# A change to a kernel

A Trainium2 kernel in raw Bass. Each change is traced through the code before it is run; then its result is given, and at the end why.

## The inputs

The reference program's inputs, by name, type and shape:

~~~text
x: float32 [4, 512, 256]
cond_1024: float32 [4, 256]
L0_cond_ln1_w: float32 [256]
L0_cond_ln1_b: float32 [256]
L0_cond_ln2_w: float32 [256]
L0_cond_ln2_b: float32 [256]
L0_cond_gamma_qkv: float32 [768]
L0_cond_gamma_attn_out: float32 [256]
L0_cond_w_qkv: float32 [256, 768]
L0_cond_b_qkv: float32 [768]
L0_cond_w_proj: float32 [256, 256]
L0_cond_b_proj: float32 [256]
L0_cond_w_fc1: float32 [256, 1024]
L0_cond_b_fc1: float32 [1024]
L0_cond_w_fc2: float32 [1024, 256]
L0_cond_b_fc2: float32 [256]
L0_cond_w_ada: float32 [256, 1536]
L0_cond_b_ada: float32 [1536]
L0_cond_gamma1: float32 [256]
L0_cond_gamma2: float32 [256]
~~~

## The kernel

This version passes the check below. Parts that the changes do not touch are left out, as marked.

~~~python
from contextlib import ExitStack
import concourse.bass as bass
from concourse import mybir
F32 = mybir.dt.float32
F32R = mybir.dt.float32r
I32 = mybir.dt.int32
ALU = mybir.AluOpType
ACT = mybir.ActivationFunctionType
AX = mybir.AxisListType
P = 128
B, N, C, H = 4, 512, 256, 16
D = C // H
MLP = 4 * C
KT = C // P
TT = N // P
NT = B * TT
G = 4
GH = H // G
FN = MLP // P
HALF = N // 2
STEPS = B * G * TT
RING = 3
EPS = 1e-6
GELU_CUBIC = 0.044715
GELU_SCALE = 0.7978845608028654
RSQRT_SEED = 1597463007.0
QROWS, MROWS = 3 * D, 2
COLS = {}
for _name, _n in (("qk_b", 4), ("qk_g", 4), ("ln1_w", 2), ("ln1_b", 2), ("ln2_w", 2), ("ln2_b", 2),
                  ("fc1_b", FN), ("ada_b", 12), ("cond", 2 * B)):
    COLS[_name] = (sum(n for _, n in COLS.values()), _n)
NCOLS = sum(n for _, n in COLS.values())
ROW_BV, ROW_GV, ROW_BP, ROW_B2 = range(4)
TROW_G1, TROW_GO, TROW_G2, TROW_AMSA, TROW_AMLP = range(5)
SH_MSA, SC_MSA, G_MSA, SH_MLP, SC_MLP, G_MLP = range(6)
ITEMS = ("stats", "recip")
MATMULS = {"qk": 3 * KT, "v": 3 * KT, "proj": 3 * KT, "fc1": 6 * KT, "fc2": 3 * FN}
PARTS = {"qk": 2, "v": 1, "proj": 1, "fc1": 2, "fc2": 6}
WEIGHT = {"qk": 0.64, "v": 0.64, "proj": 0.64, "fc1": 0.64, "fc2": 0.43, "max": 0.21, "turn1": 0.43,
          "turn2": 0.43, "maxrow": 0.43, "gate": 0.9, "ada": 0.9, "stats": 0.0, "recip": 0.0}
def make_plan():
    plan, fills = [], []
    counts = {}
    def count(*key):
        counts[key] = counts.get(key, 0) + 1
        return counts[key]
    def do(kind, *args):
        plan.append((kind, args))
    def fill(kind, *args, lo="pool", part=0, parts=1):
        if parts > 1:
            m = MATMULS[kind]
            do("part", kind, args, len(fills), m * part // parts, m * (part + 1) // parts)
            if part < parts - 1:
                return None
        eng = "act" if kind in ("turn1", "turn2", "qk", "maxrow", "fc1") else "dve"
        f = {"kind": kind, "args": args, "n": len(fills), "slot": len(fills) % RING,
             "eng": eng, "count": count("took", eng), "parted": parts > 1}
        if kind in ("turn1", "turn2", "qk"):
            f["split"] = count("split") - 1
            f["lo"], f["lo_count"] = lo, count("lo", lo)
        if kind == "fc1":
            f["gelu"] = count("gelu") - 1
        fills.append(f)
        plan.append(("fill", (f,)))
        return f
    def maxes(n):
        b, g = divmod(n, G)
        return [("max", b, g, j, t) for t in range(TT) for j in range(GH)]
    def stats(m, b):
        for t in range(TT):
            do("stats", m, b, t)
    def norm_tokens(m, b, eng="pool"):
        do("ln", {"m": m, "b": b, "n": count("ln") - 1, "eng": eng, "count": count("ln", eng)})
    def normalise(b, T, c, eng="pool"):
        do("normalise", {"b": b, "T": T, "c": c, "eng": eng, "count": count("normalise", eng),
                         "n": count("normalise") - 1})
    do("setup")
    stats(0, 0)
    norm_tokens(0, 0, "dve")
    fill("ada", 0)
    fill("turn1", 0, 0)
    fill("turn1", 0, 1, lo="dve")
    do("wq_lo")
    do("lo", fills[-1])
    fill("qk", 0, 0, 0)
    fill("qk", 0, 1, 0, lo="dve")
    do("lo", fills[-1])
    do("qk_rows", 0, 0)
    do("silu_wide")
    for t in range(TT):
        fill("v", 0, t)
    do("v_place", 0)
    fill("qk", 0, 0, 1)
    fill("qk", 0, 1, 1)
    do("qk_rows", 0, 1)
    stats(0, 1)
    norm_tokens(0, 1)
    gates = [("gate", b, m) for b in range(B) for m in range(2)]
    for _ in range(2):
        fill(*gates.pop(0))
    for k, m in enumerate(maxes(0)):
        fill(*m)
        if k % 3 == 2 and k < 12:
            fill(*gates.pop(0))
    fill("maxrow", 0, 0)
    late = []
    def trail(whole=0):
        for x in late:
            while x["stages"]:
                kind = x["stages"].pop(0)
                if kind:
                    do(kind, x["fill"])
                if x["fill"]["gelu"] >= whole:
                    break
        late[:] = [x for x in late if x["stages"]]
    def place(part, parts, kind, *args):
        if kind in ITEMS:
            do(kind, *args)
            return
        if part == 0:
            done = counts.get(("gelu",), 0)
            trail(done if kind == "fc2" else done - 1 if kind == "fc1" else 0)
        f = fill(kind, *args, part=part, parts=parts)
        if f and kind == "fc1":
            late.append({"fill": f, "stages": [None, "gelu_b", None, "gelu_c", None, "gelu_d"]})
    for s in range(STEPS):
        b, i = divmod(s, G * TT)
        n, kt = divmod(s, TT)
        own, after = [], []
        nxt = maxes(n + 1) if n + 1 < B * G else []
        lot = nxt[(0, 6, 11, 16)[kt]:(6, 11, 16, 16)[kt]]
        if kt == 3 and nxt:
            own.append(("maxrow",) + divmod(n + 1, G))
        nb, pb = b + 1, b - 1
        if nb < B:
            own += {0: [("turn1", nb, 0), ("turn1", nb, 1)],
                    1: [("qk", nb, 0, 0), ("qk", nb, 1, 0)],
                    2: [("v", nb, 0), ("v", nb, 1)],
                    4: [("v", nb, 2), ("v", nb, 3)],
                    15: [("qk", nb, 0, 1), ("qk", nb, 1, 1)]}.get(i, [])
            if i == 3:
                after.append(("residual1", nb))
            if i == 7:
                after.append(("qk_rows", nb, 0))
            if nb + 1 < B:
                if i == 11:
                    own += [("stats", 0, nb + 1, t) for t in range(TT)]
                if i == 12:
                    norm_tokens(0, nb + 1)
        if b == 0:
            if i == 1:
                own += [gates.pop(0), gates.pop(0)]
            if i == 2:
                own += [("ada", 1)]
                after.append(("residual1", 0))
            if i in (5, 6, 7, 8, 9):
                after.append(("weights", i - 5))
        if pb >= 0:
            own += {3: [x for t in range(TT) for x in (("proj", pb, t), ("stats", 1, pb, t))],
                    5: [("turn2", pb, 0), ("turn2", pb, 1)],
                    6: [("fc1", pb, 0, 0)],
                    7: [("fc1", pb, 0, 1), ("fc1", pb, 0, 2)],
                    8: [("fc1", pb, 0, 3)],
                    9: [("fc2", pb, 0)],
                    10: [("fc2", pb, 1), ("fc1", pb, 1, 0)],
                    11: [("fc1", pb, 1, 1), ("fc1", pb, 1, 2)],
                    12: [("fc1", pb, 1, 3)],
                    13: [("fc2", pb, 2)],
                    14: [("fc2", pb, 3)]}.get(i, [])
            if i == 4:
                norm_tokens(1, pb)
            if i == 6:
                after.append(("residual2", pb))
            if i == 1:
                own = [("recip", pb, 1, 0)] + own + [("recip", pb, 1, 1)]
        if i in (13, 14):
            own.append(("recip", b, 0, i - 13))
        def weight(x):
            return WEIGHT[x[0]] * PARTS.get(x[0], 1)
        share = sum(map(weight, own)) / (len(lot) + 1)
        mixed, ahead = [], 0.0
        for x in lot:
            mixed.append(x)
            ahead += share
            while own and ahead >= weight(own[0]) / 2:
                ahead -= weight(own[0])
                mixed.append(own.pop(0))
        mixed += own
        pieces = [(k, PARTS.get(x[0], 1)) + x for x in mixed for k in range(PARTS.get(x[0], 1))]
        total = sum(WEIGHT[x[2]] for x in pieces)
        done, cut = 0.0, [0, 0, len(pieces)]
        for k, x in enumerate(pieces):
            done += WEIGHT[x[2]]
            for third in range(2):
                if done <= total * (third + 1) / 3 + 0.1:
                    cut[third] = k + 1
        do("scores", s, 0)
        for x in pieces[:cut[0]]:
            place(*x)
        do("scores", s, 1)
        for x in pieces[cut[0]:cut[1]]:
            place(*x)
        if s >= 1:
            do("values", s - 1)
            if i == 0:
                do("v_place", b)
            if s % TT == 0:
                do("attn_out", n - 1)
        for x in pieces[cut[1]:]:
            place(*x)
        if b >= 1 and i in (1, 2):
            normalise(pb, 1, i - 1)
        if i in (14, 15):
            normalise(b, 0, i - 14)
        if i == 0 and b >= 1:
            do("qk_rows", b, 1)
        for x in after:
            do(*x)
    last = B - 1
    trail()
    do("values", STEPS - 1)
    do("attn_out", B * G - 1)
    for c in range(2):
        do("recip", last, 1, c)
        normalise(last, 1, c, "dve")
        for t in range(2 * c, 2 * c + 2):
            fill("proj", last, t)
            do("stats", 1, last, t)
    norm_tokens(1, last, "dve")
    fill("turn2", last, 0)
    fill("turn2", last, 1, lo="dve")
    do("lo", fills[-1])
    do("residual2", last)
    for half in range(2):
        lots = [fill("fc1", last, half, 0)]
        for k in range(1, 4):
            do("gelu_b", lots[-1])
            lots.append(fill("fc1", last, half, k))
            do("gelu_c", lots[-2])
            do("gelu_d", lots[-2])
# ... lines 241 to 246 left out
def block_program(nc, x, cols, rows, trows, w_qkv, w_proj, w_fc1, w_fc2, w_ada, out):
    plan, fills = make_plan()
    def find(kind, *args):
        for f in fills:
            if f["kind"] == kind and f["args"] == args:
                return f
        raise KeyError((kind, args))
    with ExitStack() as ctx:
        def sb(name, shape, dt=F32):
            return ctx.enter_context(nc.sbuf_tensor(name, shape, dt))
        def sem(name):
            return ctx.enter_context(nc.semaphore(name))
        X = sb("X", [P, NT, C])
# ... lines 260 to 263 left out
        QA = sb("QA", [P, H // 2, N], F32R)
        KA = sb("KA", [P, H // 2, N], F32R)
        QK = sb("QK", [P, 2, 2, N], F32R)
        PB = sb("PB", [P, 2, GH, N])
        VA = sb("VA", [P, TT, H, 2 * D])
        HT = sb("HT", [P, 2, KT, N], F32R)
        AH = sb("AH", [P, 2, KT, N], F32R)
        FULL = sb("FULL", [P, 2, N])
        NRM = sb("NRM", [P, TT, C])
        OS = sb("OS", [P, N])
        OC = sb("OC", [P, KT, N])
        LC = sb("LC", [P, KT, N])
        RW = sb("RW", [P, 4, C])
        GATE = sb("GATE", [P, B, 2, C])
        GB = sb("GB", [P, C])
        XV = sb("XV", [P, 2, 2, 2, HALF])
        XG, VG = XV[:, 0, :, :, :], XV[:, 1, :, :, :]
        XV_flat = XV[:, :, :, :, :].rearrange("p a q e n -> p (a q e n)")
        TR = XV_flat[:, 0:5 * C].rearrange("p (r c) -> p r c", r=5)
        w_praw = XV_flat[:, 5 * C:7 * C].rearrange("p (k c) -> p k c", k=KT)
        VT = sb("VT", [P, TT, C])
        PT = sb("PT", [P, C])
        ident = sb("ident", [P, P])
        MR = sb("MR", [2 * GH, N], F32R)
        nm = sb("nm", [P, TT, GH])
        ms = sb("ms", [P, TT, 2 * GH], F32R)
        PC = sb("PC", [P, NCOLS])
# ... lines 291 to 295 left out
        LA = sb("LA", [P, 2, KT, B])
        LB = sb("LB", [P, 2, KT, B])
# ... lines 298 to 304 left out
        with nc.sbuf_tensor("w_adaraw", [P, KT, 6 * C], F32) as w_adaraw:
            pass
        with nc.sbuf_tensor("w_1raw", [P, KT, MLP], F32) as w_1raw, \
                nc.sbuf_tensor("w_2raw", [P, FN, C], F32) as w_2raw:
            pass
        U = sb("U", [P, 2, FN, HALF], F32R)
        silu_wide = OC[:, :, :].rearrange("p k n -> p (k n)").rearrange("p (k b m) -> p k b m", k=KT, b=B)
        w_qraw = PB[:, 1, :, :].rearrange("p j n -> p (j n)")[:, 0:KT * 3 * C].rearrange("p (k n) -> p k n", k=KT)
        ST = [ctx.enter_context(nc.psum_tensor(f"ST{i}", [P, 2, N], F32)) for i in range(2)]
        SM = [ctx.enter_context(nc.psum_tensor(f"SM{i}", [P, N], F32)) for i in range(RING)]
        O = ctx.enter_context(nc.psum_tensor("O", [P, N], F32))
# ... lines 316 to 323 left out
        wq_hi, wq_split = sem("wq_hi"), sem("wq_split")
# ... lines 325 to 338 left out
        recip, attn_hi = sem("recip"), sem("attn_hi")
# ... lines 340 to 346 left out
        def col(name, i, n=1):
            return PC[:, COLS[name][0] + i:COLS[name][0] + i + n]
        def half_rows(h):
            return 64 * (h % 2)
        def weight_parts(i):
            if i == 0:
                return w_praw[:, :, :], wp_h[:, :, :], wp_l[:, :, :]
            if i in (1, 2):
                return w_1raw[:, i - 1, :], w1_h[:, i - 1, :], w1_l[:, i - 1, :]
            k = slice((i - 3) * FN // 2, (i - 2) * FN // 2)
            return w_2raw[:, k, :], w2_h[:, k, :], w2_l[:, k, :]
        def split_tile(f):
            if f["kind"] == "qk":
                return [QK[:, f["args"][1], i, :] for i in range(2)]
            t = HT if f["kind"] == "turn1" else AH
            return [t[:, i, f["args"][1], :] for i in range(2)]
        def divide(e, x):
            T, cs = x["T"], slice(x["c"] * HALF, (x["c"] + 1) * HALF)
            e.wait_ge(recip, x["n"] + 1)
            e.tensor_tensor(OC[:, T, cs], OC[:, T, cs], LC[:, T, cs], ALU.mult).then_inc(attn_full[x["eng"]], 1)
            e.wait_ge(attn_hi, x["n"] + 1)
            e.wait_ge(attn_full[x["eng"]], x["count"])
            e.tensor_tensor(AH[:, 1, T, cs], OC[:, T, cs], AH[:, 0, T, cs].bitcast(F32),
                            ALU.subtract).then_inc(attn_split[x["eng"]], 1)
        def newton(e, link):
            for _ in range(3):
                link(e.tensor_tensor(rt[:, :], rs[:, :], rs[:, :], ALU.mult))
                link(e.tensor_tensor(rt[:, :], rt[:, :], ve[:, :], ALU.mult))
                link(e.tensor_scalar(rt[:, :], rt[:, :], -0.5, 1.5, ALU.mult, ALU.add))
                link(e.tensor_tensor(rs[:, :], rs[:, :], rt[:, :], ALU.mult))
            link(e.tensor_tensor(nmr[:, :], mv[:, :, 0], rs[:, :], ALU.mult))
            link(e.tensor_scalar(nmr[:, :], nmr[:, :], -1.0, 0.0, ALU.mult, ALU.add))
        def write_normed(e, x):
            if x["n"] >= 1:
                old = norms[x["n"] - 1]
                e.wait_ge(filled, find(f"turn{old['m'] + 1}", old["b"], KT - 1)["n"] + 1)
            for t in range(TT):
                ins = e.tensor_scalar(NRM[:, t, :], X[:, x["b"] * TT + t, :], rs[:, t:t + 1], nmr[:, t:t + 1],
                                      ALU.mult, ALU.add)
            ins.then_inc(normed[x["eng"]], 1)
        norms = [a[0] for k, a in plan if k == "ln"]
        divisions = [a[0] for k, a in plan if k == "normalise"]
        def wait_normed(e, m, b):
            x = next(x for x in norms if (x["m"], x["b"]) == (m, b))
            e.wait_ge(normed[x["eng"]], x["count"])
        def wait_lo(e, f):
            e.wait_ge(split[f["lo"]], f["lo_count"])
        def wait_division(e, sems, upto):
            for eng in sems:
                done = [x["count"] for x in divisions[:upto] if x["eng"] == eng]
                if done:
                    e.wait_ge(sems[eng], done[-1])
        res_order = [(k, a[0]) for k, a in plan if k in ("residual1", "residual2")]
        block = ctx.enter_context(nc.Block())
        @block.sync
        def _(sp):
            for kind, a in plan:
# ... lines 404 to 428 left out
                if kind == "qk_rows":
                    b, mt = a
                    if b >= 1:
                        sp.wait_ge(scored, 2 * ((b - 1) * G * TT + (8 if mt == 0 else 16)))
                    for dst, which, parts in ((QA, 0, (0, 0, 1)), (KA, 1, (0, 1, 0))):
                        wait_lo(sp, find("qk", b, which, mt))
                        for half in range(2):
                            for blk, hl in enumerate(parts):
                                sp.dma_start(
                                    dst[64 * half + D * blk:64 * half + D * (blk + 1), 4 * mt:4 * mt + 4, :].bitcast(F32),
                                    QK[64 * half:64 * half + 64, which, hl, :].bitcast(F32)).then_inc(qk_in[mt], 16)
                if kind == "fill" and a[0]["kind"] == "maxrow":
                    b, g = a[0]["args"]
                    sp.wait_ge(rel["act"], a[0]["count"])
                    for half in range(2):
                        sp.dma_start(QA[64 * half + QROWS:64 * half + QROWS + MROWS, 2 * g:2 * g + 2, :].bitcast(F32),
                                     MR[4 * half:4 * half + 4, :].bitcast(F32)).then_inc(mrow_in[g % 2], 16)
                if kind == "attn_out":
# ... lines 447 to 449 left out
                    if n == 0:
                        sp.wait_ge(filled, find("gate", B - 1, 1)["n"] + 1)
                    if g in (0, 2) and b >= 1:
                        last_use = (b - 1) * 4 + (4 if g else 2)
                        wait_division(sp, attn_split, last_use)
                        wait_division(sp, attn_full, last_use)
                    part = slice(64 * (g % 2), 64 * (g % 2) + 64)
                    sp.dma_start(OC[part, g // 2, :], OS[0:P:2, :]).then_inc(o_in, 16)
                    sp.dma_start(LC[part, g // 2, :], OS[1:P:2, :]).then_inc(o_in, 16)
                if kind == "fill" and a[0]["kind"] == "fc2":
                    b, t = a[0]["args"]
# ... lines 461 to 465 left out
        def _(pe):
            def products(psum, left, right, tiles, lo, hi):
                parts = ((0, 0), (1, 0), (0, 1))
                mm = None
                for k in range(tiles):
                    for i, (l, r) in enumerate(parts):
                        if lo <= 3 * k + i < hi:
                            mm = pe.matmul(psum, left(l, k), right(r, k), start=(k == 0 and i == 0),
                                           stop=(k == tiles - 1 and i == 2))
                return mm
            for kind, a in plan:
                if kind == "part" or kind == "fill" and not a[0]["parted"]:
# ... lines 478 to 483 left out
                    if number >= RING and lo == 0:
                        old = fills[number - RING]
                        pe.wait_ge(rel[old["eng"]], old["count"])
                    ps = SM[number % RING]
                    if what == "ada":
# ... lines 489 to 504 left out
                    elif what in ("turn1", "turn2"):
# ... lines 506 to 508 left out
                        for t in range(TT):
                            mm = pe.transpose(ps[:, t * P:(t + 1) * P], NRM[:, t, k * P:(k + 1) * P], ident[:, :])
                    elif what == "qk":
                        b, which, mt = args
                        pe.wait_ge(wq_split, 1)
                        for k in range(KT):
                            wait_lo(pe, find("turn1", b, k))
                        c0 = which * C + mt * P
                        mm = products(ps[:, :], lambda l, k: (wqkv_h, wqkv_l)[l][:, k, c0:c0 + P],
                                      lambda r, k: HT[:, r, k, :], KT, lo, hi)
                    elif what == "v":
                        b, t = args
                        mm = products(ps[:, 0:C], lambda l, k: HT[:, l, k, t * P:(t + 1) * P],
                                      lambda r, k: (wqkv_h, wqkv_l)[r][:, k, 2 * C:3 * C], KT, lo, hi)
                    elif what == "max":
                        b, g, j, t = args
                        h = g * GH + j
                        if (g % 2, j, t) == (0, 0, 0):
                            pe.wait_ge(qk_in[g // 2], 16 * 12 * (b + 1))
                        r = half_rows(h)
                        mm = pe.matmul(ps[:, :], QA[r:r + QROWS, h // 2, t * P:(t + 1) * P],
                                       KA[r:r + QROWS, h // 2, :], start=True, stop=True)
                    elif what == "maxrow":
                        b, g = args
                        pe.wait_ge(maxed, b * G + g + 1)
# ... lines 534 to 541 left out
                    elif what == "fc1":
                        b, half, i = args
                        for k in range(KT):
                            wait_lo(pe, find("turn2", b, k))
                        pe.wait_ge(w_split, 3)
                        for e in range(lo // (3 * KT), hi // (3 * KT)):
# ... lines 548 to 551 left out
                    elif what == "fc2":
                        b, t = args
                        pe.wait_ge(w_split, 5)
                        pe.wait_ge(u_ready, (2 * b + t // 2 + 1) * FN // 2)
                        c0 = (t % 2) * P
                        mm = products(ps[:, 0:C], lambda l, k: U[:, l, k, c0:c0 + P],
# ... lines 558 to 592 left out
        def _(act):
            for kind, a in plan:
# ... lines 595 to 599 left out
                if kind == "fill" and a[0]["eng"] == "act":
# ... lines 601 to 603 left out
                    if what in ("turn1", "turn2", "qk"):
                        if f["split"] >= 2:
                            wait_lo(act, next(x for x in fills if x.get("split") == f["split"] - 2))
                        if what == "qk":
                            b, which, mt = args
# ... lines 609 to 623 left out
                    elif what == "maxrow":
# ... lines 625 to 628 left out
                        else:
                            act.wait_ge(ones_in, 32)
                        act.activation(MR[:, :], ps[0:2 * GH, :], ACT.Copy).then_inc(rel["act"], 1)
                    elif what == "fc1":
                        b, half, i = args
# ... lines 634 to 646 left out
                if kind == "scores":
                    s, half = a
                    act.wait_ge(scored, 2 * s + half + 1)
                    if s == 1:
                        act.wait_ge(wq_split, 1)
                    if s >= 2:
                        act.wait_ge(valued, s - 1)
                    act.activation(PB[:, s % 2, 2 * half:2 * half + 2, :], ST[half][:, :, :],
                                   ACT.Exp).then_inc(exped, 1)
                if kind == "attn_out":
                    n = a[0]
                    act.wait_ge(valued, TT * (n + 1))
                    if n >= 1:
                        act.wait_ge(o_in, 32 * n)
                    act.activation(OS[:, :], O[:, :], ACT.Copy).then_inc(o_copied, 1)
                if kind == "weights":
                    i = a[0]
                    act.wait_ge((wp_in, w1_in, w1_in, w2_in, w2_in)[i], 16)
                    raw, h, _l = weight_parts(i)
                    act.activation(h, raw, ACT.Copy).then_inc(w_hi, 1)
                if kind == "normalise":
                    x = a[0]
                    b, T, cs = x["b"], x["T"], slice(x["c"] * HALF, (x["c"] + 1) * HALF)
                    act.wait_ge(attn_full[x["eng"]], x["count"])
                    if b >= 1:
                        act.wait_ge(filled, find("fc1", b - 1, 1, 3)["n"] + 1)
                    act.activation(AH[:, 0, T, cs], OC[:, T, cs], ACT.Copy).then_inc(attn_hi, 1)
        @block.vector
        def _(dve):
            done = [0]
            seen_aggr = [0]
            def link(ins):
                done[0] += 1
                ins.then_inc(dve_seq, 1)
                dve.wait_ge(dve_seq, done[0])
            def take(f):
                dve.wait_ge(filled, f["n"] + 1)
                return SM[f["slot"]]
            for kind, a in plan:
# ... lines 686 to 695 left out
                if kind == "fill" and a[0]["eng"] == "dve":
# ... lines 697 to 725 left out
                    elif what == "max":
# ... lines 727 to 733 left out
                        if (j, t) == (GH - 1, TT - 1):
                            dve.wait_ge(rel["dve"], f["count"])
                            if n >= 1:
                                dve.wait_ge(filled, find("maxrow", *divmod(n - 1, G))["n"] + 1)
                            nmv = nm[:, :, :].rearrange("p t (a l) -> p t a l", a=2)
                            msv = ms[:, :, :].rearrange("p t (a s l) -> p t a s l", a=2, s=2)
# ... lines 740 to 746 left out
                    elif what == "proj":
# ... lines 748 to 755 left out
                        dve.tensor_tensor(PT[:, :], ps[:, 0:C], GATE[:, b, 0, :], ALU.mult).then_inc(rel["dve"], 1)
                        dve.wait_ge(rel["dve"], f["count"])
                        dve.tensor_tensor(xt, PT[:, :], xt, ALU.add).then_inc(x2_ready, 1)
                    elif what == "fc2":
# ... lines 760 to 766 left out
                        dve.tensor_tensor(PT[:, :], ps[:, 0:C], GATE[:, b, 1, :], ALU.mult).then_inc(rel["dve"], 1)
                        dve.wait_ge(rel["dve"], f["count"])
                        dve.tensor_tensor(X[:, k, :], PT[:, :], X[:, k, :], ALU.add).then_inc(y_ready, 1)
                if kind == "gelu_b":
                    f = a[0]
                    q = f["gelu"]
                    dve.wait_ge(rel["act"], f["count"])
                    dve.scalar_tensor_tensor(out=VG[:, q % 2, :, :], in0=VG[:, q % 2, :, :], scalar=1.0 / GELU_CUBIC,
                                             in1=XG[:, q % 2, :, :], op0=ALU.add, op1=ALU.mult).then_inc(g_mid, 1)
                if kind == "gelu_d":
# ... lines 777 to 781 left out
                    if i == 0 and (b, half) != (0, 0):
                        b0, h0 = (b, 0) if half else (b - 1, 1)
                        dve.wait_ge(filled, find("fc2", b0, 2 * h0 + 1)["n"] + 1)
                    if q == 0:
                        dve.wait_ge(w_split, 5)
# ... lines 787 to 795 left out
                if kind == "wq_lo":
                    dve.wait_ge(wq_hi, 1)
                    dve.wait_ge(wq_in, 16)
                    dve.tensor_tensor(wqkv_l[:, :, :], w_qraw, wqkv_h[:, :, :].bitcast(F32),
                                      ALU.subtract).then_inc(wq_split, 1)
                if kind == "lo":
                    f = a[0]
                    dve.wait_ge(rel["act"], f["count"])
                    h, l = split_tile(f)
                    dve.tensor_tensor(l, FULL[:, f["split"] % 2, :], h.bitcast(F32),
# ... lines 806 to 815 left out
                if kind == "ln":
                    x = a[0]
                    dve.wait_ge(stats_done, TT * (x["n"] + 1))
                    for e in range(x["n"]):
                        if e == x["n"] - 1:
                            dve.wait_ge(normed[norms[e]["eng"]], norms[e]["count"])
                    for t in range(TT):
                        ins = dve.bn_aggr(mv[:, t, :], st6[:, t, :])
# ... lines 824 to 827 left out
                    ins = dve.tensor_scalar(rs[:, :].bitcast(I32), ve[:, :].bitcast(I32), -0.5, RSQRT_SEED,
                                            ALU.mult, ALU.add)
                    if x["eng"] == "pool":
                        ins.then_inc(seeded, 1)
                    else:
                        link(ins)
                        newton(dve, link)
                        write_normed(dve, x)
                if kind == "recip":
                    b, T, c = a
                    dve.wait_ge(o_in, 32 * (G * b + 2 * T + 2))
                    cs = slice(c * HALF, (c + 1) * HALF)
                    dve.reciprocal(LC[:, T, cs], LC[:, T, cs]).then_inc(recip, 1)
                if kind == "normalise" and a[0]["eng"] == "dve":
                    divide(dve, a[0])
        @block.gpsimd
        def _(pool):
            seq = [0]
            def link(ins):
                seq[0] += 1
                ins.then_inc(pool_seq, 1)
                pool.wait_ge(pool_seq, seq[0])
            def lo(dst, full, hi):
                return pool.tensor_tensor(dst, full, hi.bitcast(F32), ALU.subtract)
            for kind, a in plan:
                if kind == "setup":
# ... lines 854 to 861 left out
                if kind == "ln" and a[0]["eng"] == "pool":
                    pool.wait_ge(seeded, a[0]["count"])
                    newton(pool, link)
                    write_normed(pool, a[0])
                if kind == "residual1" or kind == "residual2":
# ... lines 867 to 870 left out
                    if at >= 1:
                        k0, b0 = res_order[at - 1]
                        pool.wait_ge(res2 if k0 == "residual2" else res1, b0 + 1)
                    link(pool.tensor_tensor(GB[:, :], GATE[:, b, m, :], RW[:, ROW_B2 if m else ROW_BP, :], ALU.mult))
                    for t in range(TT):
                        ins = pool.tensor_tensor(X[:, b * TT + t, :], X[:, b * TT + t, :], GB[:, :], ALU.add)
                    ins.then_inc(res2 if m else res1, 1)
                if kind == "weights":
                    pool.wait_ge(w_hi, a[0] + 1)
                    raw, h, l = weight_parts(a[0])
                    lo(l, raw, h).then_inc(w_split, 1)
                if kind == "fill":
                    f = a[0]
                    what, args = f["kind"], f["args"]
                    if f.get("lo") == "pool":
                        pool.wait_ge(rel["act"], f["count"])
                        h, l = split_tile(f)
                        lo(l, FULL[:, f["split"] % 2, :], h).then_inc(split["pool"], 1)
                    if what == "gate":
                        b, m = args
                        if (b, m) == (0, 0):
# ... lines 892 to 895 left out
                            link(pool.tensor_scalar(RW[:, ROW_B2, :], RW[:, ROW_B2, :], 2.0, 1.0, ALU.mult, ALU.mult))
                        pool.wait_ge(rel["dve"], f["count"])
                        pool.tensor_tensor(GATE[:, b, m, :], GATE[:, b, m, :], TR[:, TROW_G2 if m else TROW_G1, :],
                                           ALU.mult).then_inc(gate_ready, 1)
                if kind == "v_place":
# ... lines 901 to 904 left out
                    for t in range(TT):
                        pool.wait_ge(rel["dve"], find("v", b, t)["count"])
                        pool.tensor_tensor(VA[:, t, :, 0:2 * D:2],
                                           VT[:, t, :].rearrange("p (h d) -> p h d", h=H),
                                           RW[:, ROW_GV, :].rearrange("p (h d) -> p h d", h=H),
                                           ALU.mult).then_inc(v_ready, 1)
                if kind == "gelu_d":
                    f = a[0]
                    b, half, i = f["args"]
                    q = f["gelu"]
                    pool.wait_ge(g_full, q + 1)
                    lo(U[:, 1, 2 * i:2 * i + 2, :], VG[:, q % 2, :, :], U[:, 0, 2 * i:2 * i + 2, :]).then_inc(u_ready, 1)
                if kind == "normalise" and a[0]["eng"] == "pool":
                    divide(pool, a[0])
def kernel(x, cond_1024, L0_cond_ln1_w, L0_cond_ln1_b, L0_cond_ln2_w, L0_cond_ln2_b, L0_cond_gamma_qkv,
           L0_cond_gamma_attn_out, L0_cond_w_qkv, L0_cond_b_qkv, L0_cond_w_proj, L0_cond_b_proj, L0_cond_w_fc1,
           L0_cond_b_fc1, L0_cond_w_fc2, L0_cond_b_fc2, L0_cond_w_ada, L0_cond_b_ada, L0_cond_gamma1,
           L0_cond_gamma2):
    import numpy as np
    import concourse.bacc as bacc
    from concourse.bass_utils import run_bass_kernel_spmd as run
    def spread(w):
        w = np.asarray(w)
        lead = w.shape[:-1]
        w = w.reshape(*lead, KT, 4, 2, D)
        return np.moveaxis(w, -3, -1).reshape(*lead, C)
    def tiles(v):
        return np.asarray(v).reshape(-1, P).T
    w_qkv, b_qkv, g_qkv = (np.asarray(v) for v in (L0_cond_w_qkv, L0_cond_b_qkv, L0_cond_gamma_qkv))
    w = np.concatenate([spread(w_qkv[:, 0:C]), spread(w_qkv[:, C:2 * C]), w_qkv[:, 2 * C:]], axis=1)
    qk = [np.concatenate([spread(v[0:C]), spread(v[C:2 * C])]) for v in (b_qkv, g_qkv)]
    cond = np.asarray(cond_1024).reshape(B, KT, P).transpose(2, 1, 0).reshape(P, KT * B)
    cols = np.concatenate([tiles(qk[0]), tiles(qk[1]), tiles(L0_cond_ln1_w), tiles(L0_cond_ln1_b),
                           tiles(L0_cond_ln2_w), tiles(L0_cond_ln2_b), tiles(L0_cond_b_fc1),
                           tiles(L0_cond_b_ada), cond], axis=1)
    b_ada = np.asarray(L0_cond_b_ada).reshape(6, C)
    rows = np.concatenate([b_qkv[2 * C:], g_qkv[2 * C:], np.asarray(L0_cond_b_proj), np.asarray(L0_cond_b_fc2)])
    trows = np.concatenate([np.asarray(L0_cond_gamma1), np.asarray(L0_cond_gamma_attn_out),
                            np.asarray(L0_cond_gamma2), b_ada[G_MSA], b_ada[G_MLP]])
    w_ada = np.asarray(L0_cond_w_ada)
    arrays = {"x": np.asarray(x), "cols": cols, "rows": rows[None, :], "trows": trows[None, :], "w_qkv": w,
              "w_proj": np.asarray(L0_cond_w_proj), "w_fc1": np.asarray(L0_cond_w_fc1),
              "w_fc2": np.asarray(L0_cond_w_fc2), "w_ada": w_ada}
    nc = bacc.Bacc("TRN2", target_bir_lowering=False, num_devices=1)
    arrays = {k: np.ascontiguousarray(v) for k, v in arrays.items()}
    ins = {k: nc.dram_tensor("in_" + k, v.shape, F32, kind="ExternalInput").ap() for k, v in arrays.items()}
    y = nc.dram_tensor("y", (B, N, C), F32, kind="ExternalOutput").ap()
    block_program(nc, out=y, **ins)
    r = run(nc, [{"in_" + k: v for k, v in arrays.items()}], core_ids=[0])
    return r.results[0]["y"]
~~~

## The check

Each version is built for the chip and then run in the instruction-level simulator with its race detector on. The run must end, and the outputs must be finite and agree with the reference within bounds. A version can fail by a data race, a semaphore race, a deadlock, NaN or inf, wrong values, a read of memory that it has not written, or a refusal by the build. The simulator fills memory that was never written with NaN and refuses most reads of bytes that still belong to an earlier tile. The race detector takes semaphore waits and drains, with what follows from them, as order. Queue order serves between TensorE's matmuls and transposes, except in the row-tile case below; on another engine it does not order a compute instruction's write after an earlier compute instruction's read, whatever the distance. It also counts as data races, when nothing orders them, two engines on one PSUM bank and 32-partition quadrant, reads included; two matmuls from different row tiles of one tiling mode into one bank and quadrant; and two Pool instructions in which different Q7 cores both read or both write the same 16 partitions, the cores being counted from each operand's start partition. A wait on an engine's compute instruction covers its earlier compute instructions. Most reads of SBUF or PSUM bytes last written under another tensor's name are refused, padding included.

## Change 1, to the kernel above

~~~diff
--- before.py
+++ after.py
@@ -33,11 +33,25 @@
 ROW_BV, ROW_GV, ROW_BP, ROW_B2 = range(4)
 TROW_G1, TROW_GO, TROW_G2, TROW_AMSA, TROW_AMLP = range(5)
 SH_MSA, SC_MSA, G_MSA, SH_MLP, SC_MLP, G_MLP = range(6)
-ITEMS = ("stats", "recip")
 MATMULS = {"qk": 3 * KT, "v": 3 * KT, "proj": 3 * KT, "fc1": 6 * KT, "fc2": 3 * FN}
-PARTS = {"qk": 2, "v": 1, "proj": 1, "fc1": 2, "fc2": 6}
-WEIGHT = {"qk": 0.64, "v": 0.64, "proj": 0.64, "fc1": 0.64, "fc2": 0.43, "max": 0.21, "turn1": 0.43,
-          "turn2": 0.43, "maxrow": 0.43, "gate": 0.9, "ada": 0.9, "stats": 0.0, "recip": 0.0}
+AHEAD = {
+    "turn1": (0.1, 0.5), "v": (1.1, 1.6, 2.1, 2.6), "qk0": (4.2, 4.7), "qk1": (15.1, 15.6),
+    "residual1": (3.9,), "qk_rows0": (7.99,), "qk_rows1": (16.9,)}
+STATS1, LN1 = (11.2, 11.4, 11.6, 11.8), 11.9
+BEHIND = {
+    "proj": (3.1, 3.35, 3.6, 3.85), "stats": (3.2, 3.45, 3.7, 3.95), "ln2": (4.0,),
+    "turn2": (5.4, 5.8), "residual2": (7.0,),
+    "fc1": (6.3, 7.1, 7.6, 8.3, 10.7, 11.1, 11.6, 12.3), "fc2": (9.4, 10.2, 13.6, 14.5)}
+GELU = (0.35, 0.7, 1.0)
+FC2_PARTS, FC2_EVERY = 3, 0.3
+RECIP = ((12.3, 12.8), (17.2, 17.7))
+DIVIDE = ((12.9, 13.4), (17.5, 18.0))
+ATTN_HI = ((13.3, 13.8), (17.9, 18.4))
+ATTN_LO = ((13.5, 14.0), (18.0, 18.5))
+GATES = (1.2, 1.7)
+ADA1, RESIDUAL_0 = 2.3, 3.0
+WEIGHTS = (5.9, 6.9, 7.9, 8.9, 9.9)
+MAXES, MAXROW = 3.0, 3.3
 def make_plan():
     plan, fills = [], []
     counts = {}
@@ -71,9 +85,9 @@
             do("stats", m, b, t)
     def norm_tokens(m, b, eng="pool"):
         do("ln", {"m": m, "b": b, "n": count("ln") - 1, "eng": eng, "count": count("ln", eng)})
-    def normalise(b, T, c, eng="pool"):
-        do("normalise", {"b": b, "T": T, "c": c, "eng": eng, "count": count("normalise", eng),
-                         "n": count("normalise") - 1})
+    def division(b, T, c, eng="pool"):
+        return {"b": b, "T": T, "c": c, "eng": eng, "count": count("division", eng),
+                "n": count("division") - 1}
     do("setup")
     stats(0, 0)
     norm_tokens(0, 0, "dve")
@@ -103,126 +117,107 @@
         if k % 3 == 2 and k < 12:
             fill(*gates.pop(0))
     fill("maxrow", 0, 0)
-    late = []
-    def trail(whole=0):
-        for x in late:
-            while x["stages"]:
-                kind = x["stages"].pop(0)
-                if kind:
-                    do(kind, x["fill"])
-                if x["fill"]["gelu"] >= whole:
-                    break
-        late[:] = [x for x in late if x["stages"]]
-    def place(part, parts, kind, *args):
-        if kind in ITEMS:
-            do(kind, *args)
-            return
-        if part == 0:
-            done = counts.get(("gelu",), 0)
-            trail(done if kind == "fc2" else done - 1 if kind == "fc1" else 0)
-        f = fill(kind, *args, part=part, parts=parts)
-        if f and kind == "fc1":
-            late.append({"fill": f, "stages": [None, "gelu_b", None, "gelu_c", None, "gelu_d"]})
+    timed = []
+    def at(position, kind, *args):
+        timed.append((position, len(timed), kind, args))
     for s in range(STEPS):
         b, i = divmod(s, G * TT)
         n, kt = divmod(s, TT)
-        own, after = [], []
-        nxt = maxes(n + 1) if n + 1 < B * G else []
-        lot = nxt[(0, 6, 11, 16)[kt]:(6, 11, 16, 16)[kt]]
-        if kt == 3 and nxt:
-            own.append(("maxrow",) + divmod(n + 1, G))
+        at(s, "scores", s, 0)
+        at(s + 1 / 3, "scores", s, 1)
+        if s >= 1:
+            at(s + 2 / 3, "values", s - 1)
+        if i == 0:
+            at(s + 2 / 3, "v_place", b)
+        if kt == 0 and s >= 1:
+            at(s + 2 / 3, "attn_out", n - 1)
+        if kt == 0 and n + 1 < B * G:
+            for k, m in enumerate(maxes(n + 1)):
+                at(s + (k + 0.5) * MAXES / (GH * TT), *m)
+            at(s + MAXROW, "maxrow", *divmod(n + 1, G))
+    for b in range(B):
+        t0 = b * G * TT
         nb, pb = b + 1, b - 1
         if nb < B:
-            own += {0: [("turn1", nb, 0), ("turn1", nb, 1)],
-                    1: [("qk", nb, 0, 0), ("qk", nb, 1, 0)],
-                    2: [("v", nb, 0), ("v", nb, 1)],
-                    4: [("v", nb, 2), ("v", nb, 3)],
-                    15: [("qk", nb, 0, 1), ("qk", nb, 1, 1)]}.get(i, [])
-            if i == 3:
-                after.append(("residual1", nb))
-            if i == 7:
-                after.append(("qk_rows", nb, 0))
-            if nb + 1 < B:
-                if i == 11:
-                    own += [("stats", 0, nb + 1, t) for t in range(TT)]
-                if i == 12:
-                    norm_tokens(0, nb + 1)
+            for k in range(KT):
+                at(t0 + AHEAD["turn1"][k], "turn1", nb, k)
+            for t in range(TT):
+                at(t0 + AHEAD["v"][t], "v", nb, t)
+            for mt in range(2):
+                for which in range(2):
+                    at(t0 + AHEAD[f"qk{mt}"][which], "qk", nb, which, mt)
+                at(t0 + AHEAD[f"qk_rows{mt}"][0], "qk_rows", nb, mt)
+            at(t0 + AHEAD["residual1"][0], "residual1", nb)
+        if nb + 1 < B:
+            for t in range(TT):
+                at(t0 + STATS1[t], "stats", 0, nb + 1, t)
+            at(t0 + LN1, "norm_tokens", 0, nb + 1)
         if b == 0:
-            if i == 1:
-                own += [gates.pop(0), gates.pop(0)]
-            if i == 2:
-                own += [("ada", 1)]
-                after.append(("residual1", 0))
-            if i in (5, 6, 7, 8, 9):
-                after.append(("weights", i - 5))
+            for k, g in enumerate(gates):
+                at(GATES[k], *g)
+            at(ADA1, "ada", 1)
+            at(RESIDUAL_0, "residual1", 0)
+            for k in range(5):
+                at(WEIGHTS[k], "weights", k)
+        for T in range(2):
+            for c in range(2):
+                if (b, T) < (B - 1, 1):
+                    at(t0 + RECIP[T][c], "recip", b, T, c)
+                    at(t0 + DIVIDE[T][c], "divide", b, T, c)
         if pb >= 0:
-            own += {3: [x for t in range(TT) for x in (("proj", pb, t), ("stats", 1, pb, t))],
-                    5: [("turn2", pb, 0), ("turn2", pb, 1)],
-                    6: [("fc1", pb, 0, 0)],
-                    7: [("fc1", pb, 0, 1), ("fc1", pb, 0, 2)],
-                    8: [("fc1", pb, 0, 3)],
-                    9: [("fc2", pb, 0)],
-                    10: [("fc2", pb, 1), ("fc1", pb, 1, 0)],
-                    11: [("fc1", pb, 1, 1), ("fc1", pb, 1, 2)],
-                    12: [("fc1", pb, 1, 3)],
-                    13: [("fc2", pb, 2)],
-                    14: [("fc2", pb, 3)]}.get(i, [])
-            if i == 4:
-                norm_tokens(1, pb)
-            if i == 6:
-                after.append(("residual2", pb))
-            if i == 1:
-                own = [("recip", pb, 1, 0)] + own + [("recip", pb, 1, 1)]
-        if i in (13, 14):
-            own.append(("recip", b, 0, i - 13))
-        def weight(x):
-            return WEIGHT[x[0]] * PARTS.get(x[0], 1)
-        share = sum(map(weight, own)) / (len(lot) + 1)
-        mixed, ahead = [], 0.0
-        for x in lot:
-            mixed.append(x)
-            ahead += share
-            while own and ahead >= weight(own[0]) / 2:
-                ahead -= weight(own[0])
-                mixed.append(own.pop(0))
-        mixed += own
-        pieces = [(k, PARTS.get(x[0], 1)) + x for x in mixed for k in range(PARTS.get(x[0], 1))]
-        total = sum(WEIGHT[x[2]] for x in pieces)
-        done, cut = 0.0, [0, 0, len(pieces)]
-        for k, x in enumerate(pieces):
-            done += WEIGHT[x[2]]
-            for third in range(2):
-                if done <= total * (third + 1) / 3 + 0.1:
-                    cut[third] = k + 1
-        do("scores", s, 0)
-        for x in pieces[:cut[0]]:
-            place(*x)
-        do("scores", s, 1)
-        for x in pieces[cut[0]:cut[1]]:
-            place(*x)
-        if s >= 1:
-            do("values", s - 1)
-            if i == 0:
-                do("v_place", b)
-            if s % TT == 0:
-                do("attn_out", n - 1)
-        for x in pieces[cut[1]:]:
-            place(*x)
-        if b >= 1 and i in (1, 2):
-            normalise(pb, 1, i - 1)
-        if i in (14, 15):
-            normalise(b, 0, i - 14)
-        if i == 0 and b >= 1:
-            do("qk_rows", b, 1)
-        for x in after:
-            do(*x)
+            for t in range(TT):
+                at(t0 + BEHIND["proj"][t], "proj", pb, t)
+                at(t0 + BEHIND["stats"][t], "stats", 1, pb, t)
+                at(t0 + BEHIND["fc2"][t], "fc2", pb, t)
+            at(t0 + BEHIND["ln2"][0], "norm_tokens", 1, pb)
+            for k in range(KT):
+                at(t0 + BEHIND["turn2"][k], "turn2", pb, k)
+            at(t0 + BEHIND["residual2"][0], "residual2", pb)
+            for k in range(FN):
+                at(t0 + BEHIND["fc1"][k], "fc1", pb, k // 4, k % 4)
+    opened, held = None, []
+    while timed or held:
+        if held and not opened:
+            position, _, kind, args = held.pop(0)
+        else:
+            timed.sort()
+            position, _, kind, args = timed.pop(0)
+        is_fill = kind in ("turn1", "turn2", "qk", "v", "proj", "fc1", "fc2", "max", "maxrow", "gate", "ada")
+        if opened and is_fill:
+            held.append((position, 0, kind, args))
+        elif kind == "norm_tokens":
+            norm_tokens(*args)
+        elif kind == "divide":
+            x = division(*args)
+            do("divide", x)
+            b, T, c = args
+            at(b * G * TT + ATTN_HI[T][c], "attn_hi", x)
+            at(b * G * TT + ATTN_LO[T][c], "attn_lo", x)
+        elif kind == "fc2" and FC2_PARTS > 1:
+            opened = args
+            fill(kind, *args, part=0, parts=FC2_PARTS)
+            for k in range(1, FC2_PARTS):
+                at(position + k * FC2_EVERY, "more", kind, args, k)
+        elif kind == "more":
+            kind, args, k = args
+            fill(kind, *args, part=k, parts=FC2_PARTS)
+            if k == FC2_PARTS - 1:
+                opened = None
+        elif is_fill:
+            f = fill(kind, *args)
+            if kind == "fc1":
+                for k, name in enumerate(("gelu_b", "gelu_c", "gelu_d")):
+                    at(position + GELU[k], name, f)
+        else:
+            do(kind, *args)
     last = B - 1
-    trail()
     do("values", STEPS - 1)
     do("attn_out", B * G - 1)
     for c in range(2):
         do("recip", last, 1, c)
-        normalise(last, 1, c, "dve")
+        x = division(last, 1, c, "dve")
+        for stage in ("divide", "attn_hi", "attn_lo"):
+            do(stage, x)
         for t in range(2 * c, 2 * c + 2):
             fill("proj", last, t)
             do("stats", 1, last, t)
@@ -364,6 +359,8 @@
             T, cs = x["T"], slice(x["c"] * HALF, (x["c"] + 1) * HALF)
             e.wait_ge(recip, x["n"] + 1)
             e.tensor_tensor(OC[:, T, cs], OC[:, T, cs], LC[:, T, cs], ALU.mult).then_inc(attn_full[x["eng"]], 1)
+        def divide_lo(e, x):
+            T, cs = x["T"], slice(x["c"] * HALF, (x["c"] + 1) * HALF)
             e.wait_ge(attn_hi, x["n"] + 1)
             e.wait_ge(attn_full[x["eng"]], x["count"])
             e.tensor_tensor(AH[:, 1, T, cs], OC[:, T, cs], AH[:, 0, T, cs].bitcast(F32),
@@ -385,7 +382,7 @@
                                       ALU.mult, ALU.add)
             ins.then_inc(normed[x["eng"]], 1)
         norms = [a[0] for k, a in plan if k == "ln"]
-        divisions = [a[0] for k, a in plan if k == "normalise"]
+        divisions = [a[0] for k, a in plan if k == "divide"]
         def wait_normed(e, m, b):
             x = next(x for x in norms if (x["m"], x["b"]) == (m, b))
             e.wait_ge(normed[x["eng"]], x["count"])
@@ -664,7 +661,7 @@
                     act.wait_ge((wp_in, w1_in, w1_in, w2_in, w2_in)[i], 16)
                     raw, h, _l = weight_parts(i)
                     act.activation(h, raw, ACT.Copy).then_inc(w_hi, 1)
-                if kind == "normalise":
+                if kind == "attn_hi":
                     x = a[0]
                     b, T, cs = x["b"], x["T"], slice(x["c"] * HALF, (x["c"] + 1) * HALF)
                     act.wait_ge(attn_full[x["eng"]], x["count"])
@@ -838,8 +835,10 @@
                     dve.wait_ge(o_in, 32 * (G * b + 2 * T + 2))
                     cs = slice(c * HALF, (c + 1) * HALF)
                     dve.reciprocal(LC[:, T, cs], LC[:, T, cs]).then_inc(recip, 1)
-                if kind == "normalise" and a[0]["eng"] == "dve":
+                if kind == "divide" and a[0]["eng"] == "dve":
                     divide(dve, a[0])
+                if kind == "attn_lo" and a[0]["eng"] == "dve":
+                    divide_lo(dve, a[0])
         @block.gpsimd
         def _(pool):
             seq = [0]
@@ -914,8 +913,10 @@
                     q = f["gelu"]
                     pool.wait_ge(g_full, q + 1)
                     lo(U[:, 1, 2 * i:2 * i + 2, :], VG[:, q % 2, :, :], U[:, 0, 2 * i:2 * i + 2, :]).then_inc(u_ready, 1)
-                if kind == "normalise" and a[0]["eng"] == "pool":
+                if kind == "divide" and a[0]["eng"] == "pool":
                     divide(pool, a[0])
+                if kind == "attn_lo" and a[0]["eng"] == "pool":
+                    divide_lo(pool, a[0])
 def kernel(x, cond_1024, L0_cond_ln1_w, L0_cond_ln1_b, L0_cond_ln2_w, L0_cond_ln2_b, L0_cond_gamma_qkv,
            L0_cond_gamma_attn_out, L0_cond_w_qkv, L0_cond_b_qkv, L0_cond_w_proj, L0_cond_b_proj, L0_cond_w_fc1,
            L0_cond_b_fc1, L0_cond_w_fc2, L0_cond_b_fc2, L0_cond_w_ada, L0_cond_b_ada, L0_cond_gamma1,
~~~

### Trace

1. Hunks in order.
   - The constants `ITEMS`, `PARTS` and `WEIGHT` give way to position tables. `MATMULS` stays.
   - `normalise` becomes `division`, with counts under key `division`.
   - The step loop with `trail` and `place` becomes a sorted list `timed` plus `opened`/`held`. It reorders every fill (SM ring, `filled`, `rel`), every gelu stage (XV, U, `g_mid`, `g_full`, `u_ready`), recip/divide (OC, LC, `recip`, `attn_full`), and the attention hi/lo (AH, `attn_hi`, `attn_split`).
   - The tail issues divide, attn_hi, attn_lo.
   - `divide` is split in two, `divisions` reads "divide", and ACT, DVE and Pool dispatch on the new kinds. No shape or allocation changes.

2. Does the list run? Entries are `(position, len(timed), kind, args)`. Those built up front have distinct indices. Entries added later may repeat an index, but reaching the dict in `args` would need equal position, index and kind. Two `gelu_b` entries come from different fc1 positions, and each "more" has its own. "more" carries `(kind, args, k)` and unpacks in that order. Two gates are left after the prologue (8-2-4) and `GATES` has two entries.

3. Does an open fc2 keep its slot? `do("part", ..., len(fills), ...)` names the next fill number, so no fill may come between parts. `if opened and is_fill: held.append` stops that. Parts cover 24 matmuls as 0-8, 8-16, 16-24. Positions are 9.4, 9.7, 10.0, then 10.2, 10.5, 10.8; later 13.6 to 14.2 and 14.5 to 15.1. Held maxes and fc1 k=4 (10.7) drain first once it closes. fc1 unparted needs lo=0, hi=12, giving `range(0, 2)`; the tail already issues fc1 so, and qk unparted occurs in the prologue. Lines 478-483 are left out.

4. Attention output, block b. `attn_out` for group 1 is at 8.67 and needs no later work; recip T=0 at 12.3 and 12.8 waits `o_in` 32*(4b+2). Group 3 goes out at 16.67, recip T=1 at 17.2. Pool runs divide c0 (12.9), divide c1 (13.4), lo c0 (13.5), lo c1 (14.0). ACT runs hi at 13.3 and 13.8. For n=0: divide makes `attn_full`=1, ACT waits 1, lo waits `attn_hi` 1. With divide c1 ahead, `attn_full` is 2 and lo c0 waits 1; the count is monotone and the halves are disjoint. The n order equals recip order equals hi order. The T=1 set runs 17.5, 17.9, 18.0 / 18.0, 18.4, 18.5, all before proj at 19.1.

5. Can OC, LC or AH be overwritten early? SP at g=0 of block b (16b+4.67) waits divisions up to (b-1)*4+2, and at g=2 (12.67) up to +4; those are planned by 14.0 and 18.5 of the previous block's clock, so the waits are reachable. AH under hi is guarded by `filled` of fc1(b-1,1,3), at 12.3, before 13.3. The tail uses dve: `recip` wait, `attn_full`, then `attn_hi`, the same waits as before the split.

6. The gelu chain lost `trail`, which had forced q-2 to be complete before fc1 q was planned. Positions (block clock): q0 6.3, q1 7.1, q2 7.6, q3 8.3, q4 10.7, q5 11.1, q6 11.6, q7 12.3, with gelu_d one later. q2 (7.6) follows d of q0 (7.3); q3 (8.3) follows 8.1; q7 (12.3) follows 12.1. q6 at 11.6 precedes d of q4 at 11.7. Is that a deadlock?
   - ACT's fill of q6 must somewhere await the release of slot 0 (lines 634-646 left out). The pending work is d(q4) on DVE and Pool. gelu_c(q4) is at 11.4, ahead of the fill on ACT.
   - Between 11.6 and 11.7 DVE has only a stats item and PE a `values` whose exp (11.33) lies earlier on ACT. fc1 fills are not taken by DVE. The maxes of that group ended at 10.9 and maxrow is at 11.3.
   - gelu_d on DVE waits `filled` of fc2(pb,1), closed at 10.8. Pool waits `g_full`. Neither needs ACT past 11.6, so the loop does not close.
   - `gelu_b(q6)` at 11.95 is after d(q4).

7. Does fc2 find its input? It waits `u_ready` (2b+1)*4 for half 0: d(q3) at 9.3, fc2 at 9.4. Half 1: d(q7) at 13.3, fc2 at 13.6. U half 1 overwrites after fc2(pb,1), half 0 of the next block after fc2(pb,3) at 15.1; both are planned earlier than the waiting d.

8. v and HT. turn1 at 0.1 and 0.5, v at 1.1 to 2.6, and v_place(b) at 0.67, inserted after `values`. So VT's earlier content is consumed in plan order before v(nb). The explicit VT wait is left out. qk mt=1 at 15.1/15.6 reads HT before the next turn1 at 16.1.

9. QK, QA, KA. qk mt=0 (4.2) follows the row DMAs of mt=1 at 0.9; qk mt=1 (15.1) follows those at 7.99. `qk_rows` mt=0 waits `scored` for 8 steps, whose last scores sit at 7.33; mt=1 waits 16 steps, at 15.33. max(nb,0) begins at 12.09, max(nb,2) at 16nb+4.09.

10. Maxes fill three steps. The last is at s+2.91, maxrow at s+3.3, next scores at s+4. Held ones in the last group drain at 15.1, before 15.3. Reuse of nm is ordered: PE's maxrow waits `maxed`, and DVE takes the next max only after `filled` from PE beyond it.

11. Norms and residuals. stats 11.2 to 11.8 then ln 11.9; stats 3.2 to 3.95 then ln 4.0. Each `write_normed` after the first waits on a turn already planned, in block 1 for instance turn2(pb,1) at 5.8 before 11.9, turn1(nb,1) at 0.5 before 4.0. Each proj is still followed by its stats before PT is reused. Residual order is derived from the plan: residual1(0) 3.0, residual1(1) 3.9, then 19.9 and 23.0; `res1` counts stay in b order. GATE is complete at 1.7.

12. Startup aliases. silu_wide in OC is read by gates ending at 1.7, and `attn_out` n=0 waits on the last gate's `filled`. The weights at 5.9 to 9.9 precede block 1's gelu, which waits `w_split` 5.

13. Weighing. No printed line gives a cycle, a stale count or a new unordered access. The riskiest new order is fc1 q6 ahead of gelu_d q4, closed as a cycle by gelu_c(q4) lying earlier on ACT and DVE's gelu_d needing only fc2(pb,1). Its buffer guard sits in left-out lines, as do some same-engine waits. The forecast is a pass, with remaining doubt there.

Verdict before the run: it passes the check (chance of passing: 79 in 100).

### Result

The version failed with a data race.

~~~text
RaceCondition: Single-core race (core 0)
READ(HT) without proper synchronization with prior op WRITE(HT) which is Pool instruction #45, but this READ is only synchronized with Pool instructions through #35.
Prior Instruction I-5761 :  PL TensorTensor wait:S[act_took]>=8 out=[dt.float32r@HT_set+1024:[[2048, 128], [1, 512]]] in=[dt.float32@FULL_set:[[1024, 128], [1, 512]], dt.float32@HT_set:[[2048, 128], [1, 512]]] op=AluOpType.subtract  update:S[pool_split]++1
Current Instruction I-528 :  PE Matmult out=[dt.float32@SM0_set:[[512, 128], [1, 256]]] in=[dt.float32r@wqkv_h_set+512:[[1536, 128], [1, 256]], dt.float32r@HT_set+1024:[[2048, 128], [1, 128]]] start_tensor_calc=False stop_tensor_calc=False tile_size=(128, 128) tile_position=(0, 0) 
~~~

## Trying a fix

`HT_set+1024` is `HT[:, 1, 0, :]`, the low half that Pool writes for `turn1` k=0; `act_took>=8` makes it block 1's. The PE read is `v` of block 1, t=0 (`wqkv_h_set+512`, 128 columns); its fill number 42 gives SM0. Pool #45 is unordered, since PE has only seen #35. The `v` branch has no wait: formerly `qk` at i=1 called `wait_lo` before `v` at i=2. Now `AHEAD` puts `v` at 1.1 and `qk0` at 4.2. The branch must wait for both `turn1` low halves; moving `qk` would undo the new order.

A second lost guard: `v_place` stood under `if s >= 1:`. The unguarded `at` repeats block 0's placement at 0.67, rewriting `VA` and adding four `v_ready` increments. It must be planned only for later blocks.

~~~diff
--- before.py
+++ after.py
@@ -128,5 +128,5 @@
         if s >= 1:
             at(s + 2 / 3, "values", s - 1)
-        if i == 0:
+        if i == 0 and b >= 1:
             at(s + 2 / 3, "v_place", b)
         if kt == 0 and s >= 1:
@@ -516,4 +516,6 @@
                     elif what == "v":
                         b, t = args
+                        for k in range(KT):
+                            wait_lo(pe, find("turn1", b, k))
                         mm = products(ps[:, 0:C], lambda l, k: HT[:, l, k, t * P:(t + 1) * P],
                                       lambda r, k: (wqkv_h, wqkv_l)[r][:, k, 2 * C:3 * C], KT, lo, hi)
~~~

Pool's low-half subtract waits for ACT, so `wait_lo` on both `turn1` fills orders both halves of `HT` before `v`. Those fills stand at 0.1 and 0.5, ahead of 1.1, so the wait is reachable. The other edit restores four `v_ready` increments per block. No allocation changes. The remaining risk is another wait that the old order implied, chiefly the gelu buffer guards in left-out lines once q6 is planned before `gelu_d` of q4. A pass is likelier than not. Chance of passing: 77 in 100.

The patched version passed the check.

The run confirms that the patched version is ordered under the detector; it was not run on a chip. The `wait_lo` loop cures the reported race and gives up only the freedom of `v` to start before both low halves are written. The `v_place` hunk was not tested alone, so its need rests on the code. In "(`wqkv_h_set+512`, 128 columns)" the 128 belongs to HT; the weight operand has 256. The gelu guards named as a risk did not fail.

## Why change 1 failed

The deciding rule comes from the message and from the Trainium skill's architecture page: engines synchronise only through semaphores. Before the change the `qk` waits, earlier in TensorE's queue, covered `v`. SM ring waits on `rel` reach ACT's high half, but not Pool's later subtract. A chip is exposed too, since the low half may be stale there. Whether timing would hide it was not run.

The trace in hindsight. Step 8 went wrong. It lists "turn1 at 0.1 and 0.5, v at 1.1 to 2.6" and then checks only VT and the reuse of HT. It never asks who orders Pool's write of `HT[:, 1, k, :]` before the new v, although the printed `v` branch goes from `b, t = args` straight to `products`, while `qk` and `fc1` have `wait_lo`.

The same step treats `v_place(b)` as coming after `values`. For block 0 there is no `values` at 0.67, and the prologue has already placed v. This is a separate fault that the message does not report. The patched version removes it with `b >= 1`. What it alone would produce was not run.

Step 13's "No printed line gives ... a new unordered access" is therefore false. Its denial of "a stale count" does not hold either: the repeated `v_place` leaves `v_ready` four ahead of the blocks placed, though the lines that wait on `v_ready` are left out. Step 6 also has a wrong figure: the `values` at 11.67 is `values` of step 10, whose exps are at 10 and 10.33, not 11.33. Its conclusion does not change.

To carry over. When a plan is reordered, list, for each consumer that moved or whose earlier neighbours in its engine's queue moved, the waits in its own branch and those it used to inherit from an earlier one. Do so separately for each engine that writes its input, here ACT for the high half and Pool for the low half. Check also whether moved code left the condition it was nested under.
